# A change to a kernel

A Trainium2 kernel in raw Bass. Each change is traced through the code before it is run; then its result is given, and at the end why.

## The inputs

From the reference program:

~~~python
kernel_name = 'mk_macaron_d1_jaxref_r8_90a7e0'
_drawn_inputs = setup_inputs
def setup_inputs(seed: int=0):
    np.random.seed(seed)
    _w = jnp.asarray
    def _L0_attn_setup():
        import jax, jax.numpy as jnp
        import numpy as np
        N_HEAD = 16
        EPS = 1e-05
        ROPE_BASE = 10000.0
        key = jax.random.key(seed)
        ks = jax.random.split(key, 6)
        B, T, C = (2, 256, 128)
        s = 0.02
        return {'x': jax.random.normal(ks[0], (B, T, C), dtype=jnp.float32), 'wq': jax.random.normal(ks[1], (C, C), dtype=jnp.float32) * s, 'wk': jax.random.normal(ks[2], (C, C), dtype=jnp.float32) * s, 'wv': jax.random.normal(ks[3], (C, C), dtype=jnp.float32) * s, 'wproj': jax.random.normal(ks[4], (C, C), dtype=jnp.float32) * s, 'g_rms': jnp.ones((C // N_HEAD,), dtype=jnp.float32)}
    _L0_attn_in = _L0_attn_setup()
    def _L0_ffn_setup():
        import jax, jax.numpy as jnp
        import numpy as np
        D_MODEL, D_FF, N_EXP = (128, 512, 8)
        key = jax.random.key(seed)
        ks = jax.random.split(key, 8)
        s = lambda fan_in: 1.0 / np.sqrt(fan_in)
        x = jax.random.normal(ks[0], (4, 256, D_MODEL), dtype=jnp.float32)
        Wr = jax.random.uniform(ks[1], (N_EXP, D_MODEL), jnp.float32, -s(D_MODEL), s(D_MODEL))
        br = jax.random.uniform(ks[2], (N_EXP,), jnp.float32, -s(D_MODEL), s(D_MODEL))
        W1 = jax.random.uniform(ks[3], (N_EXP, D_FF, D_MODEL), jnp.float32, -s(D_MODEL), s(D_MODEL))
        b1 = jax.random.uniform(ks[4], (N_EXP, D_FF), jnp.float32, -s(D_MODEL), s(D_MODEL))
        W2 = jax.random.uniform(ks[5], (N_EXP, D_MODEL, D_FF), jnp.float32, -s(D_FF), s(D_FF))
        b2 = jax.random.uniform(ks[6], (N_EXP, D_MODEL), jnp.float32, -s(D_FF), s(D_FF))
        return {'x': x, 'Wr': Wr, 'br': br, 'W1': W1, 'b1': b1, 'W2': W2, 'b2': b2}
    _L0_ffn_in = _L0_ffn_setup()
    _d = {'L0_attn_x': _L0_attn_in['x'], 'L0_attn_wq': _L0_attn_in['wq'], 'L0_attn_wk': _L0_attn_in['wk'], 'L0_attn_wv': _L0_attn_in['wv'], 'L0_attn_wproj': _L0_attn_in['wproj'], 'L0_attn_g_rms': _L0_attn_in['g_rms'], 'L0_ffn_Wr': _L0_ffn_in['Wr'], 'L0_ffn_br': _L0_ffn_in['br'], 'L0_ffn_W1': _L0_ffn_in['W1'], 'L0_ffn_b1': _L0_ffn_in['b1'], 'L0_ffn_W2': _L0_ffn_in['W2'], 'L0_ffn_b2': _L0_ffn_in['b2']}
    _x0 = _d['L0_attn_x']
    _d['L0_attn_x'] = jax.random.normal(jax.random.fold_in(jax.random.key(seed), 1), (16, 256, 128), dtype=_x0.dtype)
    del _x0
    return _d
def setup_inputs(seed=0):
    import zlib
    import numpy as np
    out = dict(_drawn_inputs(seed))
    spreads = {'L0_attn_g_rms': (1.0, 0.6)}
    factors = {'L0_attn_wq': 6.196, 'L0_attn_wk': 8.0, 'L0_attn_wv': 5.443, 'L0_attn_wproj': 5.307}
    for name, (base, spread) in spreads.items():
        noise = np.random.default_rng([zlib.crc32(name.encode()), seed]).standard_normal(out[name].shape)
        drawn = base * np.exp(spread * noise) if base else spread * noise
        out[name] = jnp.asarray(drawn.astype(out[name].dtype))
    for name, factor in factors.items():
        out[name] = (out[name] * factor).astype(out[name].dtype)
    return out
~~~

## The kernel

This version passes the check below. Parts that the changes do not touch are left out, as marked.

~~~python
import concourse.bass as bass
from concourse import mybir
from contextlib import ExitStack
import numpy as np
P = 128
SEQ_TILES = 2
N_SEQ = 16
N_TILES = N_SEQ * SEQ_TILES
T = SEQ_TILES * P
N_HEAD = 16
HD = P // N_HEAD
N_EXP = 8
D_FF = 512
FC = D_FF // P
EPS = 1e-5
S_TILES = N_TILES + N_EXP - 1
N_PAIR = N_TILES // 2
CH = 4
# ... lines 19 to 25 stand in the diff
SPLIT = 3 * HD
R_QK = 8
R_V = 5
MAX_LEAD = 6
QKT_LEAD = 7
FIRST = -20
# ... lines 32 to 53 stand in the diff
CAP = N_TILES * P + P
R_X2 = 15
ROUTE_LOTS = ((0, 18), (18, 26), (26, 32))
POOL_NORM_AT = 41
POOL_LOGITS_AT = 44
NORM_AT = {56: 1}
INVERSE_AT = {43: 0, 57: 1}
LOGITS_AT = {57: 1}
HOT_AT = {46: 0, 57: 1}
PICK_AT = {47: 0, 57: 1}
SEEN_AT = {48: 0, 57: 1}
RANK_AT = {51: 0, 59: 1}
PLACE_AT = {51: 0, 59: 1}
# ... lines 67 to 77 left out
def program(nc, x, wqkvT, wpT, g_rms, wrT, br, w1T, b1, w2T, b2,
# ... lines 79 to 81 left out
    ds = bass.ds
    rows = nc.dram_tensor("rows", [N_TILES * P, ROW_STEP], F32).ap()
    slots = nc.dram_tensor("slots", [N_EXP * CAP + P, ROW], F32).ap()
    mid = nc.dram_tensor("mid", [S_TILES * P, P], F32).ap()
    mid_first = nc.dram_tensor("mid_first", [SINGLE * P, P], F32).ap()
    mid_second = nc.dram_tensor("mid_second", [SECOND * P, P], F32).ap()
    x_tiles = x.rearrange("(j p) d -> p j d", p=P)
    row_tiles = rows.rearrange("(j p) d -> p j d", p=P)
    ctx = ExitStack()
    with ctx:
        def sb(name, shape, dt=F32):
            return ctx.enter_context(nc.sbuf_tensor(name, shape, dt))
        def pb(name, shape=(P, 512), dt=F32):
            return ctx.enter_context(nc.psum_tensor(name, list(shape), dt))
        def sem(name):
            return ctx.enter_context(nc.semaphore(name))
        XX = sb("XX", [P, N_TILES, ROW_STEP])
        X, Rstd, NegMr, Id = XX[:, :, 0:P], XX[:, :, P], XX[:, :, P + 1], XX[:, :, P + 2].bitcast(I32)
        XN = sb("XN", [P, 2 * SEQ_TILES, P])
        Sent = sb("Sent", [P, ROW])
# ... lines 102 to 159 left out
        Place = sb("Place", [P, N_TILES, N_EXP])
        Mod = sb("Mod", [P, N_TILES], I32)
        Div = sb("Div", [P, N_TILES], I32)
        ModF = sb("ModF", [P, N_TILES], BF16)
        DivF = sb("DivF", [P, N_TILES], BF16)
        Col = sb("Col", [P, P, 2], BF16)
        Tile = sb("Tile", [P, S_TILES, 2], BF16)
        FromEnd = sb("FromEnd", [P, N_TILES], BF16)
        Row = sb("Row", [P, 1])
        AtCol = sb("AtCol", [P, N_PAIR, P, 2], BF16)
        AtTile = sb("AtTile", [P, N_PAIR, S_TILES, 2], BF16)
        ExpC2 = AtTile[:].rearrange("p b t i -> p (b t i)")[:, 0:S_TILES * 3 * N_EXP].rearrange("p (t x) -> p t x", x=3 * N_EXP)
        Ids = sb("Ids", [P, N_PAIR, 2, S_TILES, 2], BF16)
# ... lines 173 to 182 stand in the diff
        W1 = sb("W1", [P, N_EXP * D_FF])
        Bs = sb("Bs", [P, 2, FC])
        HsT = sb("HsT", [P, 2, FC, P])
        Ys = sb("Ys", [P, R_YS, P])
        QkRaw = sb("QkRaw", [P, 2, SEQ_TILES, 2 * P + N_EXP])
        Vg = sb("Vg", [P, R_V, SEQ_TILES, N_GRP, GH * 32 + HD + 1])
        Sq = sb("Sq", [P, 2, 2, SEQ_TILES, P])
        LgT = Sq[:].rearrange("p u q t d -> p u (q t d)")
        Ss = sb("Ss", [P, 2, SEQ_TILES * 2 * N_HEAD])
        Rr = sb("Rr", [P, 2, SEQ_TILES * 2 * N_HEAD])
        Rot = sb("Rot", [P, 2, 2, SEQ_TILES, P])
        RotB = sb("RotB", [P, 2, SEQ_TILES, P])
        Rn = sb("Rn", [P, 2, SEQ_TILES * 2 * N_HEAD, HD])
        Zero = sb("Zero", [P, HD])
        HL = sb("HL", [P, 2, 2, SEQ_TILES, N_HEAD, 4, HD], F32R)
        QkT = sb("QkT", [P, R_QK, 2, T], F32R)
        Smax = sb("Smax", [P, 2, SEQ_TILES, P])
        NmaxT = sb("NmaxT", [P, 2, T], F32R)
        YuT = sb("YuT", [P, N_GRP, T])
# ... lines 202 to 206 left out
        x_in = [sem(f"x_in{c}") for c in range(N_CHUNK)]
# ... lines 208 to 214 left out
        lgT_ps = sem("lgT_ps")
# ... lines 216 to 218 left out
        stats_done = sem("stats_done")
        tables_ready = sem("tables_ready")
        ln_var = sem("ln_var")
        ln_log = sem("ln_log")
        ln_rstd = sem("ln_rstd")
        ln_shift = sem("ln_shift")
        wr_sum = sem("wr_sum")
        unit_ready = sem("unit_ready")
        wr_centred = sem("wr_centred")
        wpT_ps = sem("wpT_ps")
        wpT_ready = sem("wpT_ready")
        wpr_ps = sem("wpr_ps")
        wpr_ready = sem("wpr_ready")
        std_ready = sem("std_ready")
        logit_in = sem("logit_in")
        xr_ready = sem("xr_ready")
        x2_in = [sem(f"x2_in{u}") for u in range(R_X2)]
        sent_out = sem("sent_out")
        sent_ready = sem("sent_ready")
        lot_out = [sem(f"lot_out{i}") for i in range(len(ROUTE_LOTS))]
        lot_ready = sem("lot_ready")
        lg_terms = sem("lg_terms")
        lg_ready = sem("lg_ready")
        offs_ready = sem("offs_ready")
        xnT_ps = sem("xnT_ps")
        xnT_ready = sem("xnT_ready")
        logits_ps = sem("logits_ps")
        totals_ready = sem("totals_ready")
        after_ready = sem("after_ready")
        counts_ps = sem("counts_ps")
        slots_ready = sem("slots_ready")
        at_col = sem("at_col")
        at_tile = sem("at_tile")
# ... lines 252 to 258 stand in the diff
        xs_in = [sem(f"xs_in{u}") for u in range(R_XS)]
        ws_ready = sem("ws_ready")
        xsT_ps = sem("xsT_ps")
        xsT_ready = sem("xsT_ready")
        bs_ready = sem("bs_ready")
        xb_ready = sem("xb_ready")
        h_ps = sem("h_ps")
        hA_ready = sem("hA_ready")
# ... lines 267 to 272 stand in the diff
        lot_stats = sem("lot_stats")
        lot_terms = sem("lot_terms")
        xn_seq = sem("xn_seq")
        filled6 = sem("filled6")
        emptied6 = sem("emptied6")
        filled7 = sem("filled7")
        emptied7 = sem("emptied7")
        ss_sum = sem("ss_sum")
        ss_ready = sem("ss_ready")
        ln_ready = sem("ln_ready")
        rr_ready = sem("rr_ready")
        rot_terms = sem("rot_terms")
        rot_ready = sem("rot_ready")
# ... lines 286 to 288 left out
        max_in = [sem(f"max_in{u}") for u in range(R_QK)]
# ... lines 290 to 294 left out
        const_done = sem("const_done")
        block = ctx.enter_context(nc.Block())
        N_ALL = N_SEQ * N_GRP
        N_CONST = 16
        END = N_ALL + 5
        LOT = [None, slice(0, 2), slice(2, CH)] + [slice(CH * c, CH * c + CH) for c in range(1, N_CHUNK)]
        LN = [slice(0, N_TILES)] + LOT[1:] + [slice(a, b) for a, b in ROUTE_LOTS]
        STATS_AT = {(-3, 1)[c - 2] if c < 4 else 8 * c - 26: c + 2 for c in range(2, N_CHUNK)}
        ROOT_AT = {(-2, 2)[c - 2] if c < 4 else 8 * c - 23: c + 2 for c in range(2, N_CHUNK)}
# ... lines 304 to 314 left out
        def seq(n, lead):
            b, r = divmod(n + lead, N_GRP)
            return b if r == 0 and 0 <= b < N_SEQ else -1
# ... lines 318 to 321 left out
        use6, use7 = {}, {}
        for n in range(FIRST, END):
            for what, lead in (("yb", -5), ("nmaxT", 2), ("proj", -8)):
                if seq(n, lead) >= 0:
                    use7[what, seq(n, lead)] = len(use7) + 1
            if seq(n, -7) >= 0 or seq(n, 17) >= 0:
                use7["turn", n] = len(use7) + 1
# ... lines 329 to 333 left out
            if group(n + QKT_LEAD):
                use7["qkT", n + QKT_LEAD] = len(use7) + 1
            if n in RANK_AT:
                use6["rank", RANK_AT[n]] = len(use6) + 1
        use7["rank", len(ROUTE_LOTS) - 1] = len(use7) + 1
        rank_sems = {i: (filled6, emptied6, use6["rank", i]) for i in RANK_AT.values()}
        rank_sems[len(ROUTE_LOTS) - 1] = filled7, emptied7, use7["rank", len(ROUTE_LOTS) - 1]
        def rank_bank(i):
            return 6 if i in RANK_AT.values() else 7
        def xt_bank(n):
            return n % 2 if n < SINGLE else 0
        def y_bank(n):
            return 6 + n % 2 if n < SINGLE else 1
        def tile_expert(k, t):
# ... lines 348 to 357 stand in the diff
            return TAIL_TILE <= n < S_TILES
        def count(first, n, u):
            return len([t for t in range(first, n + 1) if t % R_YS == u])
        @block.sync
        def _(sp):
            for dst, src in ((I, ident), (Wr, wrT)):
                sp.dma_start(dst[:], src).then_inc(turn_in, 16)
            for c in range(N_CHUNK):
                a, b = c * CH, (c + 1) * CH
                sp.dma_start(X[:, a:b, :], x_tiles[:, a:b, :]).then_inc(x_in[c], 16)
            for dst, src in ((Ones, ones), (Br, br.partition_broadcast(P)), (Before, before),
                             (Rank, expert_rank), (Start, tile_start.rearrange("a t -> (a t)").partition_broadcast(P))):
                sp.dma_start(dst[:], src).then_inc(route_in, 16)
            sp.dma_start(B1rows[:], b1.rearrange("(r p) -> r p", p=P)).then_inc(b1_in, 16)
            half = N_EXP * D_FF // 2
            sp.dma_start(W1[:, 0:half], w1T[:, 0:half]).then_inc(w1_in, 16)
            sp.wait_ge(const_done, N_CONST)
# ... lines 375 to 385 stand in the diff
                sp.dma_start(Wqkv[:, 0:2 * P], wqkvT[:, 0:2 * P]).then_inc(rope_in, 16)
                sp.dma_start(Wqkv[:, 2 * P + N_EXP:3 * P + N_EXP], wqkvT[:, 2 * P:3 * P]).then_inc(rope_in, 16)
                for g in range(N_GRP):
                    for h in range(GH):
                        at = 2 * GH * HD * (g // 2) + 2 * HD * h + HD * (g % 2)
                        sp.dma_start(Wp[at:at + HD, 0:P], wpT[HD * (GH * g + h):HD * (GH * g + h + 1), :]).then_inc(wp_in, 16)
# ... lines 392 to 406 stand in the diff
                    sp.wait_ge(y_out[(n - R_X2) % R_YS], 16 * count(S_TILES, n - R_X2, (n - R_X2) % R_YS))
                first = sp.value_load(OffI[0:1, t:t + 1], min_val=0, max_val=N_EXP * CAP)
                sp.dma_start(Xs2[:, t % R_X2, :], slots[ds(first, P), :]).then_inc(x2_in[t % R_X2], 16)
            sp.wait_ge(offs_ready, 1)
            for i in range(2):
                sp.wait_ge(lot_out[i], 16 * (ROUTE_LOTS[i][1] - ROUTE_LOTS[i][0]))
            for t in range(FULL):
                fetch_tile(t)
            sp.wait_ge(sent_ready, 1)
            for e in range(N_EXP):
                first = sp.value_load(SentI[0:1, e:e + 1], min_val=0, max_val=N_EXP * CAP - P)
                sp.dma_start(slots[ds(first, P), :], Sent[:]).then_inc(sent_out, 16)
            sp.wait_ge(offs_ready, 2)
            sp.wait_ge(sent_out, 16 * (N_EXP + 1))
            sp.wait_ge(lot_out[2], 16 * (ROUTE_LOTS[2][1] - ROUTE_LOTS[2][0]))
            for t in range(FULL, S_TILES):
                fetch_tile(t)
            for u in range(R_YS):
                sp.wait_ge(y_out[u], 16 * count(S_TILES, 2 * S_TILES - 1, u))
        @block.gpsimd
        def _(pool):
            nc.gpsimd.iota(Col[:], [[1, P], [0, 2]], channel_multiplier=0, allow_small_or_imprecise_dtypes=True).then_inc(const_done, 1)
            nc.gpsimd.iota(Tile[:], [[1, S_TILES], [0, 2]], channel_multiplier=0, allow_small_or_imprecise_dtypes=True).then_inc(const_done, 1)
# ... lines 430 to 447 stand in the diff
                u = t % R_XS
                if t >= R_XS:
                    pool.wait_ge(y_ready, t - R_XS + 1)
                pool.indirect_dma_start(
                    Xs[:, u, 0:P + 2], None, rows,
                    bass.IndirectOffsetOnAxis(ap=TokI[:, t:t + 1], axis=0),
# ... lines 454 to 460 stand in the diff
                pool.indirect_dma_start(
                    slots, bass.IndirectOffsetOnAxis(ap=SlotI[:, j:j + 1], axis=0),
                    XX[:, j, 0:ROW], None,
                    bounds_check=N_EXP * CAP - 1, oob_is_err=False).then_inc(lot_out[i], 16)
            def scatter(t):
                n = S_TILES + t
                pool.wait_ge(y_ready, n + 1)
                pool.indirect_dma_start(
                    out, bass.IndirectOffsetOnAxis(ap=Xs2[:, t % R_X2, P + 2:P + 3].bitcast(I32), axis=0),
                    Ys[:, n % R_YS, :], None,
                    bounds_check=N_TILES * P - 1, oob_is_err=False).then_inc(y_out[n % R_YS], 16)
            def fetch(j):
                whole, tiles = (mid_first, SINGLE) if j < GROUPS[0] else (mid_second, SECOND) if j < GROUPS[1] else (mid, S_TILES)
                pool.indirect_dma_start(
                    X[:, j, :], None, whole,
                    bass.IndirectOffsetOnAxis(ap=SlotI[:, j:j + 1], axis=0),
                    bounds_check=tiles * P - 1, oob_is_err=False).then_inc(mid_in[lot(j)], 16)
            def lot_layernorm(i):
# ... lines 479 to 483 left out
                else:
                    pool.wait_ge(stats_done, N_CHUNK + r.stop // SEQ_TILES)
# ... lines 486 to 521 left out
            def split(b):
# ... lines 523 to 525 left out
                if b >= 2:
                    pool.wait_ge(filled7, use7["qkT", N_GRP * (b - 2) + N_GRP - 1])
                n = SEQ_TILES * N_HEAD
                if b >= len(HIGH_TILE):
                    for qk, slots in HIGH:
                        hl = HL[:, u, qk].rearrange("p t h s d -> p (t h) s d")
                        last = nc.gpsimd.tensor_tensor(hl[:, :, slots, :],
# ... lines 533 to 541 left out
            def lot_logits():
# ... lines 543 to 546 left out
                pool.wait_ge(emptied7, use7["proj", r.stop // SEQ_TILES - 1])
# ... lines 548 to 551 left out
            def step(n):
                if STATS_AT.get(n - 1, 0) >= POOL_LOTS:
                    lot_layernorm(STATS_AT[n - 1])
                if seq(n, 16) >= 0:
                    rope(seq(n, 16), 0)
                if seq(n, 11) > 0:
                    split(seq(n, 11))
                if seq(n, 14) >= 0:
                    rope(seq(n, 14), 1)
                for j in GATHER_AT.get(n, ()):
                    fetch(j)
                if n == POOL_NORM_AT:
                    lot_layernorm(N_LOT + 1)
                if n == POOL_LOGITS_AT:
                    lot_logits()
# ... lines 567 to 589 stand in the diff
                for j in range(*ROUTE_LOTS[i]):
                    place(i, j)
            nc.gpsimd.drain()
            last = list(range(*ROUTE_LOTS[2]))
            for t in range(S_TILES):
                for _ in range(2):
                    if t > LAST["place"] and last:
                        place(2, last.pop(0))
                scatter(t)
        @block.tensor
        def _(pe):
            def turn_chunk(c):
                pe.wait_ge(x_in[c], 16)
# ... lines 603 to 607 left out
            def logits(r):
# ... lines 609 to 612 left out
                last.then_inc(lgT_ps, 1)
# ... lines 614 to 618 left out
            def totals():
                pe.wait_ge(totals_ready, 1)
                pe.wait_ge(after_ready, 1)
                first, second, every = (Seen[:, j - 1, :] for j in GROUPS)
                nc.tensor.matmul(PS[:, 3, 0:2 * N_EXP], Ones[:], Seen[:, GROUPS[0] - 1:GROUPS[1]:GROUPS[1] - GROUPS[0], :], start=True, stop=True)
                nc.tensor.matmul(PS[:, 3, 2 * N_EXP:3 * N_EXP], Ones[:], every, start=True, stop=True)
                nc.tensor.matmul(PS[:, 3, 3 * N_EXP:4 * N_EXP], Before[:], first, start=True, stop=True)
                for at, ahead, own in ((4, first, second), (5, second, every)):
                    nc.tensor.matmul(PS[:, 3, at * N_EXP:(at + 1) * N_EXP], After, ahead, start=True, stop=False)
# ... lines 628 to 648 left out
            def experts(k):
                K0 = k * S_TILES
                def x_transpose(t):
                    n = K0 + t
                    pe.wait_ge(xr_ready, n + 1)
                    if n >= SINGLE:
# ... lines 655 to 671 left out
                def down(t):
# ... lines 673 to 676 left out
                    if n >= SINGLE:
                        pe.wait_ge(y_ready, n)
                    elif n >= 2:
                        pe.wait_ge(y_ready, n - 1)
                    for c in range(FC):
                        last = nc.tensor.matmul(PS[:, y_bank(n), 0:P], HsT[:, n % 2, c, :],
                                                W2[:, ds(e * D_FF + c * P, P)], start=(c == 0), stop=(c == FC - 1))
# ... lines 684 to 686 left out
                for t in range(S_TILES + 1):
# ... lines 688 to 705 left out
                    if not k:
# ... lines 707 to 710 left out
                        for n in RAMP_PE.get(t, ()):
                            step(n)
            def fill_const(count):
                for _ in range(count):
                    nc.tensor.matmul(PS[:, 7, :], Col[:, :, 0], Col[:].rearrange("p c i -> p (c i)").unsqueeze(1).to_broadcast([P, 2, 2 * P]),
                                     start=True, stop=True)
            def project_qkv(b, tt):
                if tt == 0:
                    pe.wait_ge(emptied7, use7["turn", N_GRP * b - 17])
# ... lines 720 to 723 left out
            def qk_transpose(m):
                b, g = divmod(m, N_GRP)
# ... lines 726 to 729 left out
                before7 = [k for k, v in use7.items() if v == use7["qkT", m] - 1]
                if before7 and before7[0][0] != "qkT":
                    pe.wait_ge(emptied7, use7["qkT", m] - 1)
# ... lines 733 to 737 left out
            def max_scores(m, pair):
                if pair == 0:
                    pe.wait_ge(emptied7, use7["qkT", m])
# ... lines 741 to 749 left out
                for tt in range(SEQ_TILES):
                    for h in (2 * pair, 2 * pair + 1):
                        rows = slice(32 * h, 32 * h + SPLIT)
                        last = nc.tensor.matmul(PS[:, max_bank(m, pair) + h % 2, tt * T:(tt + 1) * T],
                                                QkT[rows, m % R_QK, 0, tt * P:(tt + 1) * P],
                                                QkT[rows, m % R_QK, 1, :], start=True, stop=True)
                last.then_inc(smax_ps, 1)
            def max_transpose(b):
                pe.wait_ge(smax_ready, 2 * N_GRP * (b + 1))
                if not group(N_GRP * b - 2 + MAX_LEAD):
                    pe.wait_ge(emptied7, use7["nmaxT", b] - 1)
# ... lines 761 to 763 left out
            def scores(m):
                b, g = divmod(m, N_GRP)
                pe.wait_ge(max_in[m % R_QK], 16 * (m // R_QK + 1))
# ... lines 767 to 769 left out
                for c in range(SEQ_TILES):
                    for h in range(GH):
                        rows = slice(32 * h, 32 * h + SPLIT + 1)
                        last = nc.tensor.matmul(PS[:, score_bank(m, h // 2) + h % 2, c * T:(c + 1) * T],
                                                QkT[rows, m % R_QK, 1, c * P:(c + 1) * P],
                                                QkT[rows, m % R_QK, 0, :], start=True, stop=True)
                last.then_inc(score_ps, 1)
            def values(m):
                b, g = divmod(m, N_GRP)
# ... lines 779 to 783 left out
                for c in range(SEQ_TILES):
                    for h in range(GH):
                        at = (GH * 32 + HD + 1) * g + 32 * h - (HD + 1) * (g % 2)
                        last = nc.tensor.matmul(PS[32 * h:32 * h + 32, 6, 0:T], weights[:, c, at:at + 32], Pt[:, m % 2, h, c, :],
# ... lines 788 to 790 left out
            def y_transpose(b):
                pe.wait_ge(emptied6, use6["yu", 2 * b + 1])
                for tt in range(SEQ_TILES):
                    for p in range(2):
                        at = (2 * tt + p) * P
                        last = nc.tensor.transpose(PS[:, 7, at:at + P], YuT[:, (2 * b + p) % N_GRP, tt * P:(tt + 1) * P], I[:])
                last.then_inc(filled7, 1)
            def turn(n):
# ... lines 799 to 801 left out
                if b >= 0:
                    pe.wait_ge(emptied7, use7["yb", b])
# ... lines 804 to 810 left out
            def project(b):
                pe.wait_ge(emptied7, use7["turn", N_GRP * b + 7])
                for tt in range(SEQ_TILES):
                    last = nc.tensor.matmul(PS[:, 7, tt * (P + N_EXP):(tt + 1) * (P + N_EXP)], YnT[:, tt * P:(tt + 1) * P], Wp[:],
                                            start=True, stop=True)
                last.then_inc(filled7, 1)
            def wp_turn():
                pe.wait_ge(wp_in, 16 * N_HEAD)
                pe.wait_ge(y_ready, SINGLE)
                nc.tensor.transpose(PS[:, 7, 0:P], Wp[:, 0:P], I[:]).then_inc(wpT_ps, 1)
            def wp_router():
                pe.wait_ge(rope_in, 16 * 5)
                pe.wait_ge(wr_centred, 2)
                pe.wait_ge(wpT_ready, 1)
                nc.tensor.matmul(PS[:, 7, P:P + N_EXP], WpT[:], WrC, start=True, stop=True).then_inc(wpr_ps, 1)
            def step(n):
                if group(n):
# ... lines 828 to 833 stand in the diff
                    for key in (("yb", seq(n, -5)), ("nmaxT", seq(n, 2)), ("proj", seq(n, -8)), ("turn", n), ("qkT", n + QKT_LEAD)):
                        if key in use7:
                            pe.wait_ge(emptied7, use7[key] - 1)
                            break
                if seq(n, -5) >= 0:
                    y_transpose(seq(n, -5))
                if seq(n, 2) >= 0:
                    max_transpose(seq(n, 2))
                if seq(n, -8) >= 0:
                    project(seq(n, -8))
                if ("turn", n) in use7:
                    turn(n)
                if group(n - 1):
# ... lines 847 to 857 left out
            pe.wait_ge(const_done, 1)
# ... lines 859 to 867 left out
            logits(0)
            turn_chunk(6)
            turn_chunk(7)
            turn_logits(0)
            logits(1)
            pe.wait_ge(route_in, 16 * 5)
            pe.wait_ge(b1_in, 16)
            nc.tensor.transpose(PS[:, 4, 0:N_EXP * FC], B1rows[:], I[0:N_EXP * FC, 0:N_EXP * FC]).then_inc(b1_ps, 1)
            turn_logits(1)
            fill_const(14)
            totals()
            fill_const(22)
            invert()
# ... lines 881 to 887 stand in the diff
        @block.scalar
        def _(act):
            def copy(dst, src):
                return nc.scalar.activation(dst, src, ACT.Copy)
            def inverse_deviation(i):
                r = LN[i]
                act.wait_ge(ln_var, i + 1)
                nc.scalar.activation(LnVar[:, r], Var[:, r], ACT.Ln).then_inc(ln_log, 1)
                act.wait_ge(ln_log, i + 1)
                nc.scalar.activation(Rstd[:, r], LnVar[:, r], ACT.Exp, scale=-0.5).then_inc(ln_rstd, 1)
                if 1 <= i <= N_LOT:
                    nc.scalar.activation(Std[:, r], LnVar[:, r], ACT.Exp, scale=0.5).then_inc(std_ready, 1)
            def chunk_copy(c):
                act.wait_ge(xnT_ps, c + 1)
                copy(XT[:, c, :], PS[:, TURN_BANKS[c % len(TURN_BANKS)], :]).then_inc(xnT_ready, 1)
            def logits_copy(r):
                act.wait_ge(lgT_ps, r + 1)
                copy(LgT[:, r, :], PS[:, LGT_BANKS[r], :]).then_inc(lgT_ready, 1)
            def ids():
                act.wait_ge(at_tile, 1)
                act.wait_ge(const_done, N_CONST)
                nc.scalar.activation(Ids[:, :, 1, :, :], AtTile[:], ACT.Copy, scale=Row[:, 0:1]).then_inc(ids_ready, 1)
            def experts(k):
# ... lines 911 to 927 left out
                def w_copy(t):
# ... lines 929 to 932 left out
                    copy(Ws[:, n % R_WS, :], W1[:, ds(e * D_FF, D_FF)]).then_inc(ws_ready, 1)
# ... lines 934 to 938 left out
                def run():
                    x_evacuate(0)
                    for t in range(S_TILES):
# ... lines 942 to 954 left out
                            for n in DRAIN_SECOND.get(t, ()):
                                step(n)
                        else:
                            if t == WP_TURN:
                                act.wait_ge(wpT_ps, 1)
                                copy(WpT[:], PS[:, 7, 0:P]).then_inc(wpT_ready, 1)
                            if t in INVERSE_TILE:
                                inverse_deviation(INVERSE_TILE[t])
                            for n in RAMP_ACT.get(t, ()):
                                step(n)
                            if t in HIGH_TILE:
                                high(HIGH_TILE[t])
                return begin, run
# ... lines 968 to 973 stand in the diff
            def yu_copy(j):
                b = j // 2
                act.wait_ge(filled6, use6["yu", j])
                if b >= 2:
                    act.wait_ge(filled7, use7["yb", b - 2])
                copy(YuT[:, j % N_GRP, :], PS[:, 6, 0:T]).then_inc(emptied6, 1)
            def max_copy(b):
                act.wait_ge(filled7, use7["nmaxT", b])
                if b >= 2:
                    act.wait_ge(score_ps, N_GRP * (b - 1))
                nc.scalar.activation(NmaxT[:, b % 2, :], PS[:, 7, 0:T], ACT.Copy, bias=-1.0, scale=-1.0).then_inc(emptied7, 1)
            def turn_copy(n):
                b, c = seq(n, -7), seq(n, 17)
                act.wait_ge(filled7, use7["turn", n])
# ... lines 988 to 993 left out
                last.then_inc(emptied7, 1)
            def qkv_copy(b, tt):
# ... lines 996 to 1005 left out
                copy(Vg[:, b % R_V, tt, :, 0:GH * 32].rearrange("p k (h r) -> p k h r", r=32)[:, :, :, 0:HD],
                     PS[:, 6, 2 * P + N_EXP:3 * P + N_EXP].rearrange("p (k h d) -> p k h d", k=N_GRP, d=HD)).then_inc(emptied6, 1)
            def qkT_copy(m):
                act.wait_ge(filled7, use7["qkT", m])
                if m >= R_QK:
                    act.wait_ge(score_ps, m - R_QK + 1)
                copy(QkT[:, m % R_QK].rearrange("p q t -> p (q t)"), PS[:, 7, :]).then_inc(emptied7, 1)
# ... lines 1013 to 1020 left out
            def high(b):
                u, n = b % 2, SEQ_TILES * N_HEAD
                act.wait_ge(rn_ready, b + 1)
                for qk, slots in HIGH:
                    hl = HL[:, u, qk].rearrange("p t h s d -> p (t h) s d")
                    last = copy(hl[:, :, slots, :], Rn[:, u, n * qk:n * qk + n].unsqueeze(2).to_broadcast([P, n, 2, HD]))
                last.then_inc(hi_ready, 1)
            def step(n):
# ... lines 1029 to 1032 left out
                if ("turn", n) in use7:
# ... lines 1034 to 1054 left out
            for c in range(6, N_CHUNK):
# ... lines 1056 to 1071 left out
        def _(dve):
# ... lines 1073 to 1082 left out
            def moments(i):
# ... lines 1084 to 1086 left out
                else:
                    dve.wait_ge(stats_done, N_CHUNK + (r.stop // SEQ_TILES if i else 0))
# ... lines 1089 to 1153 left out
            def tile_experts(a, b, into):
# ... lines 1155 to 1158 left out
                return ts_(into[:, a:b], ExpF[:, a:b], float(N_EXP - 1), None, ALU.min)
# ... lines 1160 to 1164 left out
            def lot_logits(i):
                r = slice(*ROUTE_LOTS[i])
                row_shift(i + 1)
                dve.wait_ge(emptied7, use7["proj", r.stop // SEQ_TILES - 1])
# ... lines 1169 to 1217 left out
            def route():
# ... lines 1219 to 1252 left out
                dve.wait_ge(const_done, N_CONST)
# ... lines 1254 to 1268 left out
                dve.wait_ge(tok_ps, 1)
                link(nc.vector.tensor_copy(TokLo[:], PS[:, 3, S_TILES:2 * S_TILES]))
                link(nc.vector.scalar_tensor_tensor(out=TokF[:], in0=PS[:, 3, 0:S_TILES], scalar=-float(P), in1=TokLo[:],
                                                    op0=ALU.mult, op1=ALU.add))
                ts_(TokI[:], TokF[:], float(N_TILES * P), None, ALU.add).then_inc(tok_ready, 1)
                link(nc.vector.tensor_reduce(ExpF[:], ExpC2, AX, ALU.add))
                link(nc.vector.tensor_copy(ExpI[:], ExpF[:]))
                ts_(ExpI[:], ExpI[:], N_EXP - 1, None, ALU.bitwise_and).then_inc(slots_ready, 1)
                dve.wait_ge(b1_ready, 1)
                dve.wait_ge(b2_in, 16)
                ts_(B2[:], B2[:], 0.5, None, ALU.mult).then_inc(b2_ready, 1)
                dve.wait_ge(b2_ready, 1)
            def experts(k):
                K0 = k * S_TILES
                def scale(t):
                    n = K0 + t
                    u, ring, sems, xs = (t % R_X2, R_X2, x2_in, Xs2) if k else (t % R_XS, R_XS, xs_in, Xs)
                    dve.wait_ge(sems[u], 16 * (t // ring + 1))
                    if n >= 2:
                        dve.wait_ge(xsT_ps, n - 1)
                    ts_(Xr[:, n % 2, :], xs[:, u, 0:P], xs[:, u, P:P + 1], xs[:, u, P + 1:P + 2],
                        ALU.mult, ALU.add).then_inc(xr_ready, 1)
                def load(t):
                    n = K0 + t
                    e = dve.value_load(tile_expert(k, t), min_val=0, max_val=N_EXP - 1)
                    if n >= 2:
                        dve.wait_ge(hA_ready, n - 1)
                        dve.wait_ge(hB_ready, relus(n - 1))
                    nc.vector.tensor_copy(Bs[:, n % 2, :], B1T[:, ds(e * FC, FC)]).then_inc(bs_ready, 1)
                    xs = Xs2[:, t % R_X2, 0:P] if k else Xs[:, t % R_XS, 0:P]
                    tt_(xs, xs, B2[:, ds(e * P, P)], ALU.add).then_inc(xb_ready, 1)
                def relu(t):
                    n = K0 + t
                    dve.wait_ge(h_ps, n + 1)
                    dve.wait_ge(bs_ready, n + 1)
                    if n >= 2:
                        dve.wait_ge(y_ps, n - 1)
                    for c in range(2, FC):
                        last = ts_(HsT[:, n % 2, c, :], PS[:, h_bank(n) + 1, (c - 2) * P:(c - 1) * P],
                                   Bs[:, n % 2, c:c + 1], 0.0, ALU.add, ALU.max)
                    last.then_inc(hB_ready, 1)
                def output(t):
                    n = K0 + t
                    dve.wait_ge(y_ps, n + 1)
# ... lines 1313 to 1319 stand in the diff
                    nc.vector.scalar_tensor_tensor(out=Ys[:, n % R_YS, :], in0=PS[:, y_bank(n), 0:P], scalar=0.5, in1=xs,
                                                   op0=ALU.mult, op1=ALU.add).then_inc(y_ready, 1)
                scale(0)
                scale(1)
                load(0)
                for t in range(S_TILES + 1):
                    if not k and tail(t):
                        maxima(t - TAIL_TILE, 0)
                    elif t < S_TILES:
                        relu(t)
                    if t + 2 < S_TILES:
                        scale(t + 2)
                    if t + 1 < S_TILES:
# ... lines 1333 to 1341 left out
                    else:
# ... lines 1343 to 1347 left out
                        if t in NORM_TILE:
                            reload(NORM_TILE[t])
                            layernorm(NORM_TILE[t])
                        for n in RAMP_DVE.get(t, ()):
                            step(n)
                        if t == LOW_TILE:
# ... lines 1354 to 1372 left out
            def xn(b):
                dve.wait_ge(ln_rstd, lot(SEQ_TILES * b) + 1)
                if b >= 2:
                    dve.wait_ge(filled7, use7["turn", N_GRP * (b - 2) - 17])
# ... lines 1377 to 1405 left out
            def maxima(m, pair):
                b, g = divmod(m, N_GRP)
                dve.wait_ge(smax_ps, 2 * m + pair + 1)
                if b >= 2:
                    dve.wait_ge(filled7, use7["nmaxT", b - 2])
# ... lines 1411 to 1414 left out
            def y_normalise(b):
                dve.wait_ge(filled7, use7["yb", b])
# ... lines 1417 to 1419 left out
                if b >= 1:
                    dve.wait_ge(filled7, use7["turn", N_GRP * (b - 1) + 7])
                tt_(Yn[:].rearrange("p t (n j d) -> p (t n) j d", j=2, d=HD), yb[:, :, :, 0:HD],
                    Rden[:].unsqueeze(3).to_broadcast([P, SEQ_TILES * N_HEAD // 2, 2, HD]), ALU.mult)\
                    .then_inc(emptied7, 1)
            def residual(b):
                dve.wait_ge(filled7, use7["proj", b])
                xs = X[:, SEQ_TILES * b:SEQ_TILES * (b + 1), :]
# ... lines 1428 to 1430 left out
                tt_(xs, ps[:, :, 0:P], xs, ALU.add)
                tt_(lg, ps[:, :, P:P + N_EXP], lg, ALU.add).then_inc(emptied7, 1)
                dve.wait_ge(emptied7, use7["proj", b])
# ... lines 1434 to 1506 left out
            for c in range(N_CHUNK):
# ... lines 1508 to 1521 left out
def kernel(**inputs):
# ... lines 1523 to 1558 left out
    return r.results[0]["out"].reshape(N_SEQ, T, P)
~~~

## The check

Each version is built for the chip and then run in the instruction-level simulator with its race detector on. The run must end, and the outputs must be finite and agree with the reference within bounds. A version can fail by a data race, a semaphore race, a deadlock, NaN or inf, wrong values, a read of memory that it has not written, or a refusal by the build. The simulator fills memory that was never written with NaN and refuses most reads of bytes that still belong to an earlier tile.

## Change 1, to the kernel above

~~~diff
--- before.py
+++ after.py
@@ -19,7 +19,8 @@
 N_CHUNK = N_TILES // CH
 GH = 4
 N_GRP = N_HEAD // GH
-R_XS = 7
+R_XS = 15
+FIRST_XS = 7
 R_WS = 3
 R_YS = 6
 LEAD = 5
@@ -32,22 +33,24 @@
 GROUPS = (8, 16, N_TILES)
 SINGLE, SECOND = GROUPS[0] + N_EXP - 1, GROUPS[1] + N_EXP - 1
 TAIL_TILE = S_TILES - 6
-RAMP_PE = {23: (-19, -18, -17), 24: (-16,), 25: (-15, -14), 26: (-13,), 27: (-12,), 28: (-11, -10), 31: (-9,), 32: (-8, -7)}
+RAMP_PE = {22: (-19, -18, -17), 23: (-16,), 24: (-15, -14), 25: (-13,), 26: (-12,), 27: (-11, -10), 29: (-9,), 31: (-8, -7)}
 RAMP_ACT = dict(RAMP_PE)
-RAMP_DVE = {22: (-20,), 25: (-19, -18, -17, -16), 26: (-15, -14, -13), 29: (-12, -11), 30: (-10, -9), 32: (-8, -7)}
-RAMP_POOL = {24: (-20, -19, -18, -17, -16), 26: (-15, -14), 28: (-13, -12), 29: (-11, -10), 33: (-9, -8, -7), 34: (-6, -5), 36: (-4,),
+RAMP_DVE = {21: (-20,), 24: (-19, -18, -17, -16), 25: (-15, -14, -13), 27: (-12, -11), 28: (-10,), 29: (-9,), 31: (-8,), 32: (-7,)}
+RAMP_POOL = {23: (-20, -19, -18, -17, -16), 25: (-15, -14), 27: (-13, -12), 28: (-11, -10), 32: (-9, -8), 33: (-7,), 34: (-6, -5), 36: (-4,),
              37: (-3,), 38: (-2, -1)}
 for RAMP_X in (RAMP_PE, RAMP_ACT, RAMP_DVE):
     RAMP_X.update({t: (t - S_TILES,) for t in range(TAIL_TILE, S_TILES)})
 RAMP_END = 0
-NORM_TILE = {20: 1, 23: 2, 28: 3}
-INVERSE_TILE = {21: 1, 24: 2, 29: 3}
-HIGH_TILE = {30: 0, 33: 1}
-LOW_TILE = 31
+NORM_TILE = {19: 1, 22: 2, 26: 3}
+INVERSE_TILE = {20: 1, 23: 2, 27: 3}
+HIGH_TILE = {28: 0, 33: 1}
+LOW_TILE = 30
+COPY_TILE = {SINGLE + 2: 0, SECOND + 3: 1}
+NMAX_TILE = S_TILES - 4
 TABLES_TILE = 12
 WP_TURN, WP_ROUTER = SINGLE + 1, SINGLE + 2
-EARLY_LOADS = {15: (0,), 16: (1,), 17: (2,), 19: (3,), 20: (4,), 21: (5,), 23: (6,), 24: (7,), 26: (8,), 28: (9,), 30: (10,), 31: (11,),
-               33: (12,), 34: (13,), 35: (14,), 36: (15,)}
+EARLY_LOADS = {15: (0, 1), 16: (2,), 17: (3,), 18: (4,), 19: (5,), 20: (6,), 21: (7,), 24: (8,), 26: (9,), 28: (10,), 30: (11,),
+               32: (12,), 33: (13,), 34: (14,), 35: (15,)}
 N_LOT = 1 + N_CHUNK
 ROW = P + 3
 ROW_STEP = P + 16
@@ -173,10 +176,10 @@
         TokLo = sb("TokLo", [P, S_TILES])
         TokF = sb("TokF", [P, S_TILES])
         TokI = sb("TokI", [P, S_TILES], I32)
-        Xs = sb("Xs", [P, R_XS, ROW])
         Xs2 = AtCol[:].rearrange("p b d i -> p (b d i)").bitcast(F32)[:, 0:R_X2 * ROW].rearrange("p (u r) -> p u r", r=ROW)
         Xr = sb("Xr", [P, 2, P])
         Pt = sb("Pt", [P, 2, GH, SEQ_TILES, T])
+        Xs = Pt[:].rearrange("p u h c t -> p (u h c t)")[:, 0:R_XS * ROW].rearrange("p (u x) -> p u x", x=ROW)
         XT = Pt[:].rearrange("p u h c t -> p (u h c t)").rearrange("p (c x) -> p c x", c=N_CHUNK)
         XsT = sb("XsT", [P, 2, P])
         Ws = sb("Ws", [P, R_WS, D_FF])
@@ -252,7 +255,7 @@
         ids_ready = sem("ids_ready")
         tok_ps = sem("tok_ps")
         tok_ready = sem("tok_ready")
-        rows_out = [sem(f"rows_out{c}") for c in range(N_CHUNK)]
+        rows_out = sem("rows_out")
         b1_ps = sem("b1_ps")
         b1_ready = sem("b1_ready")
         b2_ready = sem("b2_ready")
@@ -267,6 +270,7 @@
         hB_ready = sem("hB_ready")
         y_ps = sem("y_ps")
         y_ready = sem("y_ready")
+        copied = [sem(f"copied{i}") for i in range(2)]
         y_kept = [sem(f"y_kept{u}") for u in range(R_YS)]
         y_out = [sem(f"y_out{u}") for u in range(R_YS)]
         mid_in = [sem(f"mid_in{i}") for i in range(N_LOT + 1)]
@@ -348,10 +352,6 @@
             return (Exp2I if k and t >= FULL else ExpI)[0:1, t:t + 1]
         def h_bank(n):
             return 4 if tail(n) else 2 + 2 * (n % 2)
-        def copies(s):
-            return 1 + (s < SECOND) + (s < SINGLE)
-        def kept(n, u):
-            return sum(copies(s) for s in range(n + 1) if s % R_YS == u)
         def relus(n):
             return n - min(max(n - TAIL_TILE, 0), S_TILES - TAIL_TILE)
         def tail(n):
@@ -375,11 +375,16 @@
             sp.wait_ge(ln_shift, 1)
             for c in range(N_CHUNK):
                 a, b = c * CH, (c + 1) * CH
-                sp.dma_start(row_tiles[:, a:b, :], XX[:, a:b, :]).then_inc(rows_out[c], 16)
+                sp.dma_start(row_tiles[:, a:b, :], XX[:, a:b, :]).then_inc(rows_out, 16)
             sp.dma_start(B2[:], b2.partition_broadcast(P)).then_inc(b2_in, 16)
             sp.dma_start(W1[:, half:], w1T[:, half:]).then_inc(w1_in, 16)
             for a in (0, half):
                 sp.dma_start(W2[:, a:a + half], w2T[:, a:a + half]).then_inc(w2_in, 16)
+            def maxima_rows(b):
+                sp.wait_ge(emptied7, use7["nmaxT", b])
+                for g in range(N_GRP):
+                    sp.dma_start(QkT[SPLIT:P:32, (N_GRP * b + g) % R_QK, 0, :].bitcast(F32),
+                                 NmaxT[g:P:32, b % 2, :].bitcast(F32)).then_inc(max_in[(N_GRP * b + g) % R_QK], 16)
             def late_loads():
                 for dst, src in ((G8, g_rms.partition_broadcast(P)), (Cos, rope_cos), (Sin, rope_sin)):
                     sp.dma_start(dst[:], src).then_inc(rope_in, 16)
@@ -392,15 +397,21 @@
                 sp.dma_start(slots[N_EXP * CAP:N_EXP * CAP + P, :], Sent[:]).then_inc(sent_out, 16)
             for s in range(S_TILES):
                 sp.wait_ge(y_ready, s + 1)
-                for into in (mid_first, mid_second, mid)[3 - copies(s):]:
-                    sp.dma_start(into[s * P:(s + 1) * P, :], Ys[:, s % R_YS, :]).then_inc(y_kept[s % R_YS], 16)
+                into = mid_first if s < SINGLE else mid_second if s < SECOND else mid
+                sp.dma_start(into[s * P:(s + 1) * P, :], Ys[:, s % R_YS, :]).then_inc(y_kept[s % R_YS], 16)
+                if s in COPY_TILE:
+                    tiles, whole, more = ((SINGLE, mid_first, mid_second), (SECOND, mid_second, mid))[COPY_TILE[s]]
+                    for u in range(R_YS):
+                        sp.wait_ge(y_kept[u], 16 * count(0, tiles - 1, u))
+                    if COPY_TILE[s]:
+                        sp.wait_ge(copied[0], 16)
+                    sp.dma_start(more[0:tiles * P, :], whole).then_inc(copied[COPY_TILE[s]], 16)
+                if s == NMAX_TILE:
+                    maxima_rows(0)
                 if s == LATE_LOADS:
                     late_loads()
-            for b in range(N_SEQ):
-                sp.wait_ge(emptied7, use7["nmaxT", b])
-                for g in range(N_GRP):
-                    sp.dma_start(QkT[SPLIT:P:32, (N_GRP * b + g) % R_QK, 0, :].bitcast(F32),
-                                 NmaxT[g:P:32, b % 2, :].bitcast(F32)).then_inc(max_in[(N_GRP * b + g) % R_QK], 16)
+            for b in range(1, N_SEQ):
+                maxima_rows(b)
             def fetch_tile(t):
                 n = S_TILES + t
                 if t >= R_X2:
@@ -430,18 +441,19 @@
             nc.gpsimd.memset(XX[:, :, ROW:ROW_STEP], 0.0).then_inc(const_done, 1)
             nc.gpsimd.iota(FromEnd[:], [[-1, N_TILES]], base=N_TILES, channel_multiplier=0, allow_small_or_imprecise_dtypes=True).then_inc(const_done, 1)
             nc.gpsimd.iota(Row[:], [[0, 1]], channel_multiplier=1, allow_small_or_imprecise_dtypes=True).then_inc(const_done, 1)
-            nc.gpsimd.memset(Xs[:], 0.0).then_inc(const_done, 1)
             nc.gpsimd.memset(Smax[:], 0.0).then_inc(const_done, 1)
             nc.gpsimd.memset(HL[:, :, :, :, :, 3, :].rearrange("p u q t h d -> p (u q t h) d").bitcast(F32), 0.0).then_inc(const_done, 1)
             nc.gpsimd.memset(Vg[:], 0.0).then_inc(const_done, 1)
             nc.gpsimd.iota(Region[:], [[CAP, N_EXP]], channel_multiplier=0, allow_small_or_imprecise_dtypes=True).then_inc(const_done, 1)
             nc.gpsimd.iota(Id[:], [[P, N_TILES]], channel_multiplier=1).then_inc(const_done, 1)
             nc.gpsimd.memset(Sent[:], 0.0).then_inc(const_done, 1)
-            pool.wait_ge(const_done, 12)
+            pool.wait_ge(const_done, 11)
             nc.gpsimd.iota(Sent[:, P + 2:P + 3].bitcast(I32), [[0, 1]], base=N_TILES * P, channel_multiplier=0).then_inc(const_done, 1)
             nc.gpsimd.memset(Vg[:].rearrange("p u t k c -> p (u t k) c")[:, :, 0:GH * 32]
                              .rearrange("p n (h r) -> p n h r", r=32)[:, :, :, HD:HD + 1], 1.0).then_inc(const_done, 1)
             nc.gpsimd.memset(Zero[:], 0.0).then_inc(const_done, 1)
+            pool.wait_ge(lgT_ps, 2)
+            nc.gpsimd.memset(Xs, 0.0).then_inc(const_done, 1)
             nc.gpsimd.memset(HL[:, :, 1, :, :, 3, 0:1].rearrange("p u t h d -> p u (t h) d").bitcast(F32), 1.0).then_inc(const_done, 1)
             pool.wait_ge(const_done, N_CONST)
             def gather(t):
@@ -454,7 +466,7 @@
                     bounds_check=N_TILES * P - 1, oob_is_err=False).then_inc(xs_in[u], 16)
             def stored(tiles):
                 for u in range(R_YS):
-                    pool.wait_ge(y_kept[u], 16 * kept(tiles - 1, u))
+                    pool.wait_ge(y_kept[u], 16 * count(0, tiles - 1, u))
             def place(i, j):
                 if j == ROUTE_LOTS[i][0]:
                     pool.wait_ge(lot_ready, i + 1)
@@ -567,23 +579,27 @@
                 if n == DRAIN_AT:
                     nc.gpsimd.drain()
             pool.wait_ge(tok_ready, 1)
-            for c in range(N_CHUNK):
-                pool.wait_ge(rows_out[c], 16)
-            for t in range(R_XS):
+            pool.wait_ge(rows_out, 16 * N_CHUNK)
+            for t in range(FIRST_XS):
                 gather(t)
+            ahead = list(range(FIRST_XS, S_TILES))
             for t in range(S_TILES):
-                if t + R_XS < S_TILES:
-                    gather(t + R_XS)
+                pool.wait_ge(y_ready, t + 1)
+                for _ in range(1 + t % 2 if t < SINGLE else t >= SECOND - 1):
+                    if ahead:
+                        gather(ahead.pop(0))
                 for j in EARLY_LOADS.get(t, ()):
                     if j == 0:
                         stored(SINGLE)
                         pool.wait_ge(tables_ready, 1)
                     if j == GROUPS[0]:
                         stored(SECOND)
+                        pool.wait_ge(copied[0], 16)
                     fetch(j)
                 for n in RAMP_POOL.get(t, ()):
                     step(n)
             stored(S_TILES)
+            pool.wait_ge(copied[1], 16)
             for n in range(RAMP_END, END):
                 step(n)
             for i in range(2):
@@ -828,6 +844,8 @@
                     scores(n)
                 if n in RANK_AT:
                     rank(RANK_AT[n])
+                if n == 0:
+                    pe.wait_ge(y_ready, S_TILES)
                 if group(n + MAX_LEAD) and n >= 0:
                     max_scores(n + MAX_LEAD, 0)
                 if not group(n + MAX_LEAD):
@@ -881,7 +899,6 @@
             fill_const(18)
             pe.wait_ge(w2_in, 16 * 2)
             experts(0)
-            pe.wait_ge(y_ready, S_TILES)
             for n in range(RAMP_END, TAIL):
                 step(n)
             experts(1)
@@ -968,6 +985,8 @@
             def exps(m, pair):
                 if pair == 0:
                     act.wait_ge(score_ps, m + 1)
+                    if m == 0:
+                        act.wait_ge(y_ready, S_TILES)
                 nc.scalar.activation(Pt[:, m % 2, 2 * pair:2 * pair + 2, :, :].rearrange("p h c t -> p (h c t)"),
                                      PS[:, score_bank(m, pair):score_bank(m, pair) + 2, :].rearrange("p h t -> p (h t)"),
                                      ACT.Exp, bias=1.0).then_inc(exp_ready, 1)
@@ -1313,7 +1332,7 @@
                     dve.wait_ge(xb_ready, n + 1)
                     if n >= R_YS:
                         if n - R_YS < S_TILES:
-                            dve.wait_ge(y_kept[n % R_YS], 16 * kept(n - R_YS, n % R_YS))
+                            dve.wait_ge(y_kept[n % R_YS], 16 * count(0, n - R_YS, n % R_YS))
                         else:
                             dve.wait_ge(y_out[n % R_YS], 16 * count(S_TILES, n - R_YS, n % R_YS))
                     xs = Xs2[:, t % R_X2, 0:P] if k else Xs[:, t % R_XS, 0:P]
~~~

### Trace

1. The diff in order:
 - Constants: `R_XS` 7→15, new `FIRST_XS`; the ramp, norm, inverse, high and low tables move; new `COPY_TILE`, `NMAX_TILE`; `EARLY_LOADS` moves.
 - `Xs` becomes a view of `Pt`, beside `XT`.
 - `rows_out` becomes one semaphore; `copied[0..1]` is added; `copies` and `kept` go.
 - SP: one store per tile, two DRAM-to-DRAM copies, `maxima_rows(0)` inside the tile loop.
 - Pool: the `Xs` memset moves behind `lgT_ps`; `const_done` 12→11; `y_kept` counts change; a new gather loop waits on `y_ready`.
 - PE: the `y_ready` wait moves into `step(0)`. ACT: the same wait enters `exps(0,0)`. DVE: the `y_kept` count changes.

2. Sizes. `Xs` takes 15*131 = 1965 floats. `Pt[:, 0]` is 4*2*256 = 2048, so `Xs` lies in `Pt[:, 0]` only. `XT` is 8*512 = 4096, and `Xs` covers part of chunks 0 to 3. A separate buffer disappears, so space falls. The view is sliced as `Xs2` is; memset and the indirect DMA both take such SBUF operands.

3. Does the memset overrun live `XT`? ACT writes chunks, PE `logits(r)` reads them and does `last.then_inc(lgT_ps, 1)`; there are two calls, and `pool.wait_ge(lgT_ps, 2)` stands directly before the memset. Closed. Does PE in turn need that memset? Printed PE waits for `const_done` 1 only, and outside Pool the waits for `N_CONST` are in SP after its x loads, in `ids()` and in `route()`. No cycle is visible.

4. `const_done` count: Col, Tile, XX, FromEnd, Row, Smax, HL, Vg, Region, Id, Sent make 11, matching the new wait. Sent iota, Vg ones, Zero, Xs and HL ones make 16 = `N_CONST`. The ones still follow their own memsets. Padding rows skipped by the bounds check read zero, as the pool waits for 16 before gathering.

5. Gather ring. Tiles 0..6 go first. For t=0..14 the count is 1,2,1,2,..., in total 22, so tiles 7..28. For t=15..21 it is 0; t=22..31 give tiles 29..38. Tile 15 needs `y_ready` 1; tile 28 needs 14 and the loop has waited for 15; tile 38 needs 24 and has 32. Does DVE starve? `scale(t+2)` at trip 27 needs tile 29, gathered once `y_ready` is 23. Closed. Each `xs_in[u]` has one DMA in flight, since reuse follows `y_ready` of that slot.

6. `rows_out`: eight DMAs share it, but the sole wait is 16*8 = 128, the full total. By the Trainium skill's DMA page only an intermediate value is ambiguous. Closed.

7. Intermediate results. s=0..14 go to `mid_first`, 15..22 to `mid_second`, 23..38 to `mid`. At s=17 SP waits for `y_kept` over tiles 0..14. Could tile 15 on `y_kept[3]` fill in for tile 9? The wait is 32 (tiles 3, 9). Tile 15's store follows `y_ready` 16, whose DVE output waited for `y_kept[3]` at 16*count(0,9,3) = 32. So tile 9 had landed. Closed. The copy fills rows of tiles 0..14, disjoint from 15..17.

8. At s=26 SP waits for tiles 0..22 and `copied[0]`, then fills `mid` tiles 0..22; tiles 23..26 are disjoint. Slot 5: tiles 5, 11, 17 give 48, already met before tile 23 was stored; slot 4 expects 64 with tile 22, and 28 is not issued. Shapes are 15*128 and 23*128 rows on both sides. Readers: j=0 at pool t=15 waits for `stored(SINGLE)`; j=8 at t=24 for `stored(SECOND)` and `copied[0]`; j≥16 come after `stored(S_TILES)` and `copied[1]`.

9. Does `maxima_rows(0)` at s=35 hang SP? It needs nmaxT 0, produced at PE step -2, trip 37, after `smax_ready` 8. Tile 38's output needs only tile 32 kept (slot 2), and SP has issued stores through 35. Pool steps up to -1 do not follow `stored(S_TILES)`. So PE, DVE and ACT reach trip 37 without SP. The DMA writes row 24 of each head block in slots 0..3 after max scores 0..3 were consumed, as `emptied7` orders. No cycle.

10. Pool gating. Now each t waits for `y_ready` t+1. Before, `gather(t+7)` waited for the same value up to t=31; the gate is new from t=32. Fetches for norms: lots 1, 2 and 3 are fetched at t=15, 16-17 and 18-21, against DVE norms at 19, 22 and 26. Rope(0,1) is pool step -14, t=25; ACT `high(0)` at 28 and DVE low at 30 come later, and PE's first transpose at 31. Split(1) is pool step -7, t=33, against qk transpose 4 at PE step -3, trip 36. Xn for batch 2 sits at 28, behind inverse 3 at 27, as it sat at 30 behind 29.

11. Could a DVE ramp step wait on a pool step gated by a later output? Pool -13, -12 now sit at 27, DVE -12, -11 also at 27, where before they were 28 and 29. The waits of the DVE step are left out; a need of DVE -11 for rope(1,0) would bite. Nothing printed shows one: the printed `high` wait needs `rn_ready` only at 28 and 33. This stays a residual risk.

12. Moved PE wait. `experts(0)` ends with tile 38's y in bank 1, xT in bank 0, tail h in banks 4 and 5. Scores(0) takes four banks and now precedes the wait. Is bank 1 among them? `score_bank` is left out. The wait before `max_scores(6, 0)` fits scores in 2..5 and maxima next in 0,1, but the printed lines do not prove it. Banks 4 and 5 are free, because down(38) consumes h after its evacuation.

13. `Pt` overwrite: `exps(0,0)` writes `Pt[:, 0]` over `Xs`. DVE's output reads `xs` last, and ACT waits for `y_ready` S_TILES first. All gathers landed before their scale. `exps(1)` writes `Pt[:, 1]`, at float 2048 onward, past 1965. `Ids` and phase-two `Xs2` lie elsewhere.

14. Weighing: no fault is certain. The riskiest new access is `Xs` inside `Pt`, closed by `pool.wait_ge(lgT_ps, 2)` at one end and `act.wait_ge(y_ready, S_TILES)` at the other. Residual risks are a bank-1 overlap in scores(0) and a ramp cycle. The forecast is a pass.

Verdict before the run: it passes the check (chance of passing: 73 in 100).

### Result

The version passed the check. It also gave the right result on a Trainium2 chip.

## Why change 1 passed

A near version deadlocked:

~~~text
DeadlockException: Deadlock detected!
simulate(): machine quiescent with 16 timeline(s) still parked — deadlock:
  Core 0: PL waits for an instruction of its own.
  Core 0: PL is stuck at I-987 (Iota, kernel.py:452): const_done (Sem245) is 11 and must be >= 
~~~

From that version to this one (the hunks that bear on the fault; 8 others are left out):

~~~diff
--- before.py
+++ after.py
@@ -449,5 +448,5 @@
             nc.gpsimd.iota(Id[:], [[P, N_TILES]], channel_multiplier=1).then_inc(const_done, 1)
             nc.gpsimd.memset(Sent[:], 0.0).then_inc(const_done, 1)
-            pool.wait_ge(const_done, 12)
+            pool.wait_ge(const_done, 11)
             nc.gpsimd.iota(Sent[:, P + 2:P + 3].bitcast(I32), [[0, 1]], base=N_TILES * P, channel_multiplier=0).then_inc(const_done, 1)
             nc.gpsimd.memset(Vg[:].rearrange("p u t k c -> p (u t k) c")[:, :, 0:GH * 32]
~~~

The place that broke most easily is Pool's intermediate `const_done` wait. The change moves the `Xs` memset, one increment, behind `pool.wait_ge(lgT_ps, 2)`, because `Xs` now shares `Pt` with `XT`. Before the first wait Pool now issues the increments of Col, Tile, XX, FromEnd, Row, Smax, HL, Vg, Region, Id and Sent: 11. `pool.wait_ge(const_done, 11)` matches. The other five (Sent iota, Vg ones, Zero, `Xs`, HL ones) bring it to `N_CONST` = 16.

The near version kept `pool.wait_ge(const_done, 12)`. Its message has Pool stuck at an Iota with "const_done (Sem245) is 11 and must be >= ", cut off there. That fits the Sent iota behind this wait: the twelfth increment stands after the wait on the same queue, so Pool waits for an instruction of its own. In the starting kernel the `Xs` memset stood before the wait and supplied the twelfth.

The rule comes from code and message: where the waiting engine alone raises the semaphore, the increments it issues ahead of a wait must be able to reach its value. The near version's other differences are in hunks that are left out here; the message names none of them.

The overlay itself is kept right by `pool.wait_ge(lgT_ps, 2)` and by `act.wait_ge(y_ready, S_TILES)` in `exps`.

The trace in hindsight. Step 4 decided it: its recount gives 11 before the wait and 16 in all.

One sentence in step 4 is false: "Padding rows skipped by the bounds check read zero". That holds only for the first use of each slot, tiles 0 to 14. Tiles 15 to 38 reuse slots, where a skipped row keeps an earlier tile's finite data, already changed by `load`.

Steps 10 (Xn for batch 2), 11 and 12 rested partly on left-out lines: DVE `step`, the rope waits and `score_bank`. The pass settles in the simulator the doubts about a ramp cycle and a bank-1 overlap; the chip run gave the right result but does not prove the absence of an overlap.

To carry over. When an instruction that increments a counting semaphore moves past a wait on the same engine, recount the increments still ahead of each intermediate wait as well as the total, and check what must finish before the moved write to an overlaid buffer.
